# A change to a kernel

A Trainium2 kernel in raw Bass. Each change is traced through the code before it is run; then its result is given, and at the end why.

## The inputs

From the reference program:

~~~python
kernel_name = 'mk_lm_tower_d2_tok_ids512_r4_5a3b27'
~~~

The reference program's inputs, by name, type and shape:

~~~text
x: int32 [1, 2048]
L0_tok_conv_w: float32 [128, 8000, 3]
L0_attn_g: float32 [128]
L0_attn_W1: float32 [128, 128]
L0_attn_b1: float32 [128]
L0_attn_W2: float32 [128, 128]
L0_attn_b2: float32 [128]
L0_attn_dw_w: float32 [128, 128, 9]
L0_attn_dw_b: float32 [128]
L0_attn_pw_w: float32 [128, 128, 1]
L0_attn_pw_b: float32 [128]
L0_attn_Wi: float32 [128, 128]
L0_attn_bi: float32 [128]
L0_attn_Wr: float32 [128, 128]
L0_attn_br: float32 [128]
L0_attn_lam: float32 [128]
L0_attn_Wm1: float32 [128, 512]
L0_attn_bm1: float32 [512]
L0_attn_Wm2: float32 [512, 128]
L0_attn_bm2: float32 [128]
L0_ffn_Wg: float32 [128, 8]
L0_ffn_W1: float32 [8, 128, 128]
L0_ffn_b1: float32 [8, 128]
L0_ffn_W2: float32 [8, 128, 128]
L0_ffn_b2: float32 [8, 128]
L0_ffn_gamma: float32 [8, 128]
L0_ffn_beta: float32 [8, 128]
L1_attn_A: float32 [64, 64]
L1_attn_Bm: float32 [64, 128]
L1_attn_Cm: float32 [128, 64]
L1_attn_Dm: float32 [128, 128]
L1_attn_Wi: float32 [128, 128]
L1_attn_bi: float32 [128]
L1_attn_Wo: float32 [128, 128]
L1_attn_bo: float32 [128]
L1_attn_gamma: float32 [128]
L1_attn_beta: float32 [128]
L1_ffn_gate_w: float32 [16, 128]
L1_ffn_re_w1: float32 [16, 128, 512]
L1_ffn_re_b1: float32 [16, 512]
L1_ffn_re_w2: float32 [16, 512, 128]
L1_ffn_re_b2: float32 [16, 128]
L1_ffn_se_w1: float32 [2, 128, 512]
L1_ffn_se_b1: float32 [2, 512]
L1_ffn_se_w2: float32 [2, 512, 128]
L1_ffn_se_b2: float32 [2, 128]
~~~

## The kernel

This version passes the check below. Parts that the changes do not touch are left out, as marked.

~~~python
from contextlib import ExitStack
import concourse.bass as bass
from concourse import mybir
F32 = mybir.dt.float32
I32 = mybir.dt.int32
BF16 = mybir.dt.bfloat16
U32 = mybir.dt.uint32
ALU = mybir.AluOpType
ACT = mybir.ActivationFunctionType
AX = mybir.AxisListType
P = 128
T = 2048
NT = T // P
GT = 4
NG = NT // GT
GC = GT * P
TAPS0 = 3
K = 9
HALO = K // 2
MULT = 4
E0 = 8
E1 = 16
TOP1 = 4
SHARED = 2
ES = E1 + SHARED
FC = 4
NS = 64
LN_EPS = 1e-5
RMS_EPS = 1e-6
SQD = float(P) ** 0.5
SCAN_LEVELS = 7
POW_LEVELS = 4 + SCAN_LEVELS - 1
COLS = ["g", "b1", "b2", "dw_b", "pw_b", "bi", "br", "lam", "bm1_0", "bm1_1", "bm1_2", "bm1_3",
        "gamma", "beta"] + [f"moe_b1_{e}" for e in range(E0)]
ROW_BM2, ROW_BI, ROW_BO, ROW_B2, ROW_GAMMA = 0, 1, 2, 3, 3 + E0
ROWS = 3 + 2 * E0
FH = FC * P
XRING = 8
NACC = 4
RT = -(-(T * TOP1 // P + E1 - 1) // XRING) * XRING
LEAD = 3
GLEAD = 5
R_COMB = P
RW = P + E1
class BankQueue:
    def __init__(self, nc, ctx, name, banks, keys):
        self.banks = banks
        self.at = {key: n for n, key in enumerate(keys)}
        assert len(self.at) == len(keys)
        self.filled = ctx.enter_context(nc.semaphore(f"{name}_filled"))
        self.emptied = ctx.enter_context(nc.semaphore(f"{name}_emptied"))
        self.issued = 0
    def fill(self, pe, key):
        n = self.at[key]
        assert n == self.issued, (key, n, self.issued)
        self.issued += 1
        if n >= 2:
            pe.wait_ge(self.emptied, n - 1)
        return self.banks[n % 2]
    def full(self, eng, key):
        n = self.at[key]
        eng.wait_ge(self.filled, n + 1)
        return self.banks[n % 2]
    def taken(self, eng, key):
        eng.wait_ge(self.emptied, self.at[key] + 1)
def lm_tower_kernel(nc, ids, table, consts, cols, rows, attn_w, dw_w, wm1, wm2, moe_wg, moe_w1, moe_w2,
                    moe_beta, ssm_a, ssm_bT, ssm_c, ssm_d, ssm_wiT, ssm_woT, gate_wT, ffn_w1, ffn_w2, ffn_b1, ffn_b2,
                    consts_bf, slot_consts, rows_dram, sums_dram, out):
    with ExitStack() as ctx:
        def sb(name, shape, dt=F32):
            return ctx.enter_context(nc.sbuf_tensor(f"sb_{name}", shape, dt))
        def sem(name):
            return ctx.enter_context(nc.semaphore(name))
# ... lines 74 to 95 left out
        b1T = sb("b1T", [P, ES * FC])
# ... lines 97 to 101 left out
        def column(name):
            n = COLS.index(name)
            return col[:, n:n + 1]
        def spread_row(at, n=1):
            return row[:, at * P:(at + n) * P]
        tok = sb("tok", [P, NT + 2], I32)
# ... lines 108 to 151 left out
        chosen = sb("chosen", [P, NT, E1], BF16)
        rank = area_st[:, TOP1 * NT * E1:(TOP1 + 1) * NT * E1].rearrange("p (i e) -> p i e", i=NT)
        cnt = sb("cnt", [P, 6, E1])
        cnt_i = sb("cnt_i", [P, E1], I32)
# ... lines 156 to 174 left out
        pst = ctx.enter_context(nc.psum_tensor("pst", [P, 8, GC], F32))
        bank = [pst[:, b, :] for b in range(8)]
        G, I = range(NG), range(NT)
        tr = BankQueue(nc, ctx, "transposed", bank[0:2],
                       [("xT_a", g) for g in G] + [("xT_b", g) for g in G] + [("xT_c", g) for g in G]
                       + [("combT0", g) for g in G] + [("xT_d", g) for g in G] + [("uT", g) for g in G]
                       + [("xT_e", g) for g in G] + [("list",)] + [("combT1", g) for g in G])
        ma = BankQueue(nc, ctx, "for_act", bank[2:4],
                       [("l2", g) for g in G] + [(w, c) for c in G for w in ("r", "i")]
                       + [("hid0", g, e) for g in G for e in range(E0)]
                       + [("hid1", g, e, f) for g in G for e in range(SHARED) for f in range(FC)])
        mv_keys = [("woC",), ("woD",)]
        for i in range(NT):
            mv_keys += [("q", i)] + ([("pow", i)] if i < POW_LEVELS else [])
        mv_keys += [("l1", g) for g in G] + [(w, c) for c in G for w in ("z", "lx")]
        mv_keys += [("wm1", g, m) for g in G for m in range(MULT)]
        mv_keys += [("state", i) for i in I] + [("carry", k) for k in range(SCAN_LEVELS)]
        mq = BankQueue(nc, ctx, "for_dve", bank[4:6], mv_keys)
        tm_keys = [("pT", g) for g in G] + [("out0", g) for g in G] + [("logit0", g) for g in G]
        tm_keys += [("beta0", g) for g in G] + [("y0", i, half) for i in I for half in range(2)]
        tm_keys += [("hm", g) for g in G] + [("y_ssm", g) for g in G] + [("logit1", g) for g in G]
        tm_keys += [("y1", 0), ("y1", 1), ("rank",), ("y1", 2), ("y1", 3)]
        tm_keys += [("b2", g) for g in G]
        tm = BankQueue(nc, ctx, "token_major", bank[6:8], tm_keys)
        ld_const = sem("ld_const")
        ld_ids = sem("ld_ids")
        ld_ssm = sem("ld_ssm")
        ld_attn = sem("ld_attn")
        ld_moe = sem("ld_moe")
        ld_rows = sem("ld_rows")
        ld_shared = sem("ld_shared")
        ld_w1 = sem("ld_w1")
        ld_w2 = sem("ld_w2")
        gathered_in = [sem(f"gathered_in{n}") for n in range(XRING)]
# ... lines 209 to 225 left out
        dma_started = sem("dma_started")
        hid1_used = sem("hid1_used")
        total_ready = sem("total_ready")
        emb = [sem(f"emb{g}") for g in G]
# ... lines 230 to 237 left out
        ix_ready = sem("ix_ready")
        decay_ready = sem("decay_ready")
        prod_ready = sem("prod_ready")
        x1_ready = sem("x1_ready")
        ssq_ready = sem("ssq_ready")
        base_ready = sem("base_ready")
        gelu_ready = sem("gelu_ready")
        hid_ready = sem("hid_ready")
        centered = sem("centered")
        exp0_ready = sem("exp0_ready")
        gate0_dve = sem("gate0_dve")
        comb0_ready = sem("comb0_ready")
        y0_ready = sem("y0_ready")
        sq0_ready = sem("sq0_ready")
        ss0_ready = sem("ss0_ready")
        sd0_ready = sem("sd0_ready")
        v0_ready = sem("v0_ready")
        moe_ready = sem("moe_ready")
        hb_ready = sem("hb_ready")
        h2_base = sem("h2_base")
        exp1_dve = sem("exp1_dve")
        exp1_act = sem("exp1_act")
        comb1_ready = sem("comb1_ready")
        acc_ready = sem("acc_ready")
        out_done = sem("out_done")
        X_A, X_B, X_C, X_D, X_U, X_E = (NG * n for n in range(6))
        V_A, V_C, V_D, V_U, V_E = (NG * n for n in range(5))
        hid0 = work[:, 0:2 * E0 * GC].rearrange("p (s e c) -> p s e c", s=2, e=E0)
        hidm = work[:, 0:2 * MULT * GC].rearrange("p (s e c) -> p s e c", s=2, e=MULT)
        hid1 = late[:].rearrange("p s (e c) -> p s e c", e=FC)
        YR = 8
        def y_of(n):
            return early[:, 0:2, :].rearrange("p a (n c) -> p (a n) c", c=GC)[:, n % YR, :]
        def z_of(n):
            return early[:, 2:4, :].rearrange("p a (n c) -> p (a n) c", c=GC)[:, n % YR, :]
# ... lines 273 to 275 left out
        def routed_steps(eng, step, lead=LEAD):
            full = (RT - GLEAD - 1) // XRING
            for u in range(-lead, XRING):
                step(u, 0)
            with eng.Fori(1, full) as k:
                for u in range(XRING):
                    step(u, k)
            for u in range(XRING * full, RT):
                step(u, 0)
        block = ctx.enter_context(nc.Block())
        @block.sync
        def _(sp):
# ... lines 288 to 300 left out
            for dst, src in ((w_g0, moe_wg), (w_e1, moe_w1), (w_e2, moe_w2), (w_beta, moe_beta),
                             (w_g1, gate_wT), (w_b2, ffn_b2)):
                sp.dma_start(dst[:], src).then_inc(ld_moe, 16)
            for dst, src in ((b1T, ffn_b1), (tri, consts_bf[:, 0:P]), (ones, consts_bf[:, P:2 * P])):
                sp.dma_start(dst[:], src).then_inc(ld_shared, 16)
            sp.wait_ge(blank_ready, 1)
            sp.wait_ge(x_ready, NG)
            sp.dma_start(rows_dram[T:T + P, :], blank[:]).then_inc(blank_stored, 16)
            for a in range(NACC):
                sp.dma_start(sums_dram[a].rearrange("(n p) c -> p n c", p=P),
                             blank[:, 0:P].unsqueeze(1).to_broadcast([P, NT + 1, P])).then_inc(blank_stored, 16)
            sp.wait_ge(tm.filled, tm.at[("y0", NT - 1, 1)] + 1)
            sp.dma_start(w_sh1[:], ffn_w1[:, E1:ES, :]).then_inc(ld_shared, 16)
            sp.dma_start(w_sh2[:], ffn_w2[:, E1:ES, :]).then_inc(ld_shared, 16)
            sp.dma_start(w_e2_all[:], ffn_w2[:, 0:E1, :].rearrange("p e f -> p (e f)")).then_inc(ld_w2, 16)
            sp.wait_ge(moe_ready, NT)
# ... lines 317 to 330 left out
        def _(pool):
            steps = [0]
            def link(ins):
                steps[0] += 1
                ins.then_inc(pool_step, 1)
                pool.wait_ge(pool_step, steps[0])
            nc.gpsimd.memset(blank[:], 0.0).then_inc(blank_ready, 1)
            link(nc.gpsimd.memset(gathered[:, NT + 1, :], 0.0))
            pool.wait_ge(ld_ids, 16)
            for j in range(NT + 2):
                n = P - 1 if j == NT + 1 else P
                g = max(0, min((j - 2) // GT, NG - 1))
                pool.indirect_dma_start(
                    out=gathered[0:n, j, :], out_offset=None, in_=table,
                    in_offset=bass.IndirectOffsetOnAxis(ap=tok[0:n, j:j + 1], axis=0)).then_inc(emb[g], 16)
            pool.wait_ge(ld_rows, 16)
            for g in G:
                s = slice(g * GT, (g + 1) * GT)
                pool.wait_ge(x1_ready, g + 1)
                link(nc.gpsimd.tensor_tensor(h[:, s, :], h[:, s, :], skip[:, s, :], ALU.add))
                nc.gpsimd.tensor_tensor(
                    h[:, s, :], h[:, s, :],
                    spread_row(ROW_BM2).unsqueeze(1).to_broadcast([P, GT, P]), ALU.add).then_inc(base_ready, 1)
            for n in range(2 * NT):
                pool.wait_ge(y0_ready, n + 1)
                if n >= YR:
                    pool.wait_ge(moe_ready, (n - YR) // 2 + 1)
                nc.gpsimd.tensor_tensor(z_of(n), y_of(n), spread_row(ROW_GAMMA + 4 * (n % 2), 4),
                                        ALU.mult).then_inc(v0_ready, 1)
            for g in G:
                s = slice(g * GT, (g + 1) * GT)
                pool.wait_ge(x_ready, X_D + g + 1)
                nc.gpsimd.tensor_tensor(
                    h[:, s, :], h[:, s, :],
                    spread_row(ROW_BO).unsqueeze(1).to_broadcast([P, GT, P]), ALU.add).then_inc(h2_base, 1)
            pool.wait_ge(pos_ready, 1)
            for i in I:
                if i >= 4:
                    pool.wait_ge(list_done, i - 3)
                for k in range(TOP1):
                    ins = nc.gpsimd.tensor_scalar(tile_hot[:, i % 4, k, :], tile_no, stile[:, k, i:i + 1],
                                                  id1[:, i:i + 1], ALU.is_equal, ALU.mult)
                ins.then_inc(tile_hot_ready, 1)
            pool.wait_ge(rows_stored, 16)
            pool.wait_ge(blank_stored, 16 * (1 + NACC))
            def gather_rows(n, k):
                pool.wait_ge(ids_ready, n + 1 + k * XRING)
                if n >= XRING or not isinstance(k, int):
                    pool.wait_ge(ry_emptied, n + 1 - XRING + k * XRING)
                pool.sem_inc(dma_started, 1)
                pool.indirect_dma_start(
                    out=xin[:, n % XRING, :], out_offset=None, in_=rows_dram,
                    in_offset=bass.IndirectOffsetOnAxis(ap=ids_in[:, n % XRING:n % XRING + 1], axis=0)
                    ).then_inc(gathered_in[n % XRING], 16)
            def add_rows(n, k):
                a = n % NACC
                pool.wait_ge(ry_emptied, n + 1 + k * XRING)
                if n >= NACC or not isinstance(k, int):
                    pool.wait_ge(summed[a], 16 * (n // NACC + k * (XRING // NACC)))
                pool.sem_inc(dma_started, 1)
                pool.indirect_dma_start(
                    out=sums_dram[a],
                    out_offset=bass.IndirectOffsetOnAxis(ap=ids_in[:, n % XRING:n % XRING + 1], axis=0),
                    in_=yout[:, a, :], in_offset=None, compute_op=ALU.add).then_inc(summed[a], 16)
            def step(s, k):
                if s + GLEAD < RT and s + GLEAD >= 0:
                    gather_rows(s + GLEAD, k)
                if s >= 0:
                    add_rows(s, k)
            routed_steps(pool, step, GLEAD)
        @block.scalar
        def _(act):
            def root(first, g):
                s = slice(g * GT, (g + 1) * GT)
                act.wait_ge(var_ready, first + g + 1)
                if first == V_A:
                    nc.scalar.activation(nrm[:, s], mv[:, s, 1], ACT.Sqrt, scale=float(P))
                nc.scalar.activation(std[:, s], mv[:, s, 1], ACT.Sqrt, bias=eps_ln).then_inc(std_ready, 1)
            def take_xT(key, g, scale=None, bias=None):
                src = tr.full(act, (key, g))
                dst = xT[:, g * GC:(g + 1) * GC]
                if scale is None:
                    nc.scalar.copy(dst, src).then_inc(tr.emptied, 1)
                elif bias is None:
                    nc.scalar.activation(dst, src, ACT.Copy, scale=scale).then_inc(tr.emptied, 1)
                else:
                    nc.scalar.activation(dst, src, ACT.Identity, scale=scale, bias=bias).then_inc(tr.emptied, 1)
            eps_ln = LN_EPS
            act.wait_ge(ld_const, 64)
# ... lines 420 to 427 left out
            for g in G:
                src = ma.full(act, ("l2", g))
                nc.scalar.activation(gl[:, g * GC:(g + 1) * GC], src, ACT.Gelu,
                                     bias=column("b2")).then_inc(ma.emptied, 1)
            for c in G:
                for key, dst, b in (("r", rg, "br"), ("i", ig, "bi")):
                    src = ma.full(act, (key, c))
                    nc.scalar.activation(dst[:, c * GC:(c + 1) * GC], src, ACT.Sigmoid,
                                         bias=column(b)).then_inc(ma.emptied, 1)
            ma.taken(act, ("i", NG - 1))
            act.wait_ge(lam_dve, 4)
            nc.scalar.activation(ra[:], rg[:], ACT.Exp, scale=lamv[:, 8:9]).then_inc(decay_ready, 1)
            nc.scalar.activation(rb[:], rg[:], ACT.Exp, scale=lamv[:, 9:10]).then_inc(decay_ready, 1)
            act.wait_ge(decay_ready, 2)
            nc.scalar.activation(rb[:], rb[:], ACT.Sqrt, scale=-1.0, bias=1.0).then_inc(decay_ready, 1)
            for g in G:
                act.wait_ge(x1_ready, g + 1)
# ... lines 445 to 453 left out
            for g in G:
                for m in range(MULT):
                    n = g * MULT + m
                    src = mq.full(act, ("wm1", g, m))
                    if n >= 2:
                        act.wait_ge(hid_ready, n - 1)
                    nc.scalar.activation(zc[:, n % 2, :], src, ACT.Gelu,
                                         bias=column(f"bm1_{m}")).then_inc(gelu_ready, 1)
            for g in G:
                root(V_C, g)
# ... lines 464 to 467 left out
            for g in G:
                src = tr.full(act, ("combT0", g))
                nc.scalar.copy(combT[0:E0, g * GC:(g + 1) * GC], src[0:E0, :]).then_inc(tr.emptied, 1)
            def hidden0(g):
                if g >= 2:
                    act.wait_ge(tm.filled, tm.at[("y0", (g - 1) * GT - 1, 1)] + 1)
                for e in range(E0):
                    src = ma.full(act, ("hid0", g, e))
                    nc.scalar.activation(hid0[:, g % 2, e, :], src, ACT.Relu,
                                         bias=column(f"moe_b1_{e}")).then_inc(ma.emptied, 1)
            def squares(i):
                for half in range(2):
                    act.wait_ge(y0_ready, 2 * i + half + 1)
                    y = y_of(2 * i + half)
                    for q in range(4):
                        e = 4 * half + q
                        ins = nc.scalar.activation(sq[:, half, q * P:(q + 1) * P], y[:, q * P:(q + 1) * P],
                                                   ACT.Square, accum_out=ss[:, i, e:e + 1])
                ins.then_inc(sq0_ready, 1)
                act.wait_ge(sq0_ready, i + 1)
                nc.scalar.activation(ss[:, i, :], ss[:, i, :], ACT.Sqrt, scale=1.0 / P,
                                     bias=eps_ln).then_inc(sd0_ready, 1)
            hidden0(0)
            for g in G:
                if g + 1 < NG:
                    hidden0(g + 1)
                for i in range(g * GT, (g + 1) * GT):
                    squares(i)
            for g in G:
                root(V_D, g)
            for g in G:
                take_xT("xT_d", g)
            for g in G:
                root(V_U, g)
            for g in G:
                take_xT("uT", g, scale=column("gamma"), bias=column("beta"))
            for g in G:
                root(V_E, g)
            for g in G:
                take_xT("xT_e", g)
            act.wait_ge(exp1_dve, 1)
            nc.scalar.activation(lg1[:], lg1[:], ACT.Exp).then_inc(exp1_act, 1)
            act.wait_ge(exp1_dve, 2)
            nc.scalar.activation(top[:, :, 0:TOP1], top[:, :, 0:TOP1], ACT.Exp).then_inc(exp1_act, 1)
            act.wait_ge(ld_shared, 80)
            for g in G:
                for e in range(SHARED):
                    n = g * SHARED + e
                    if g and e < SHARED - 1:
                        act.wait_ge(hid1_used, g)
                    elif g:
                        act.wait_ge(tm.filled, tm.at[("y1", g - 1)] + 1)
                    for f in range(FC):
                        b = (E1 + e) * FC + f
                        src = ma.full(act, ("hid1", g, e, f))
                        nc.scalar.activation(hid1[:, n % 2, f, :], src, ACT.Gelu,
                                             bias=b1T[:, b:b + 1]).then_inc(ma.emptied, 1)
            src = tr.full(act, ("list",))
            nc.scalar.copy(list_f[:], src[:, 0:RT]).then_inc(tr.emptied, 1)
            for g in G:
                src = tr.full(act, ("combT1", g))
                nc.scalar.copy(combT[:, g * GC:(g + 1) * GC], src[0:ES, :]).then_inc(tr.emptied, 1)
            act.wait_ge(slot_ready, 1)
            def step(s, k):
                n = s + 1
                if n < 0 or n >= RT:
                    return
                at = k * XRING + n
                act.wait_ge(rt_filled, at + 1)
                e = act.value_load(expert_of[0:1, bass.ds(at, 1)], min_val=0, max_val=E1 - 1)
                for f in range(FC):
                    ins = nc.scalar.activation(hT[:, n % 2, f, :], bank[4 + n % 2][:, f * P:(f + 1) * P],
                                               ACT.Gelu, bias=b1T[:, bass.ds(e * FC + f, 1)])
                ins.then_inc(rt_emptied, 1)
            routed_steps(act, step)
        @block.vector
        def _(dve):
            steps = [0]
            def mark(ins):
                steps[0] += 1
                ins.then_inc(dve_step, 1)
            def settle():
                dve.wait_ge(dve_step, steps[0])
            def link(ins):
                mark(ins)
                settle()
            def stats(src, g):
                for i in range(g * GT, (g + 1) * GT):
                    ins = nc.vector.bn_stats(bn[:, i, :], src[:, i, :])
                link(ins)
                for i in range(g * GT, (g + 1) * GT):
                    ins = nc.vector.bn_aggr(mv[:, i, :], bn[:, i, :])
                ins.then_inc(var_ready, 1)
            def normalise(src, dst, first, g, scale=None, signal=True):
                s = slice(g * GT, (g + 1) * GT)
                if scale is None:
                    dve.wait_ge(std_ready, first + g + 1)
                    link(nc.vector.reciprocal(rstd[:, s], std[:, s]))
                    scale = rstd
                for i in range(g * GT, (g + 1) * GT):
                    ins = nc.vector.tensor_scalar(dst[:, i, :], src[:, i, :], mv[:, i, 0:1],
                                                  scale[:, i:i + 1], ALU.subtract, ALU.mult)
                if signal:
                    ins.then_inc(x_ready, 1)
                else:
                    mark(ins)
            def copy_out(queue, key, dst, rows=P, width=GC):
                src = queue.full(dve, key)
                nc.vector.tensor_copy(dst, src[0:rows, 0:width]).then_inc(queue.emptied, 1)
            dve.wait_ge(ld_const, 64)
            mark(nc.vector.memset(lpad[:, 0:HALO], 0.0))
            mark(nc.vector.memset(lpad[:, HALO + T:], 0.0))
            mark(nc.vector.memset(carry[:, 0:1], 0.0))
            link(nc.vector.memset(comb[:, :, E1:ES], 1.0 / SHARED))
            dve.wait_ge(ld_const, 64)
            lam = column("lam")
# ... lines 584 to 670 left out
            for g in G:
                for m in range(MULT):
# ... lines 673 to 675 left out
                    if m == 0 and g >= 2:
                        dve.wait_ge(tm.filled, tm.at[("out0", g - 2)] + 1)
                    mark(nc.vector.scalar_tensor_tensor(
                        out=hidm[:, g % 2, m, :], in0=src, scalar=column(f"bm1_{m}"), in1=zc[:, n % 2, :],
# ... lines 680 to 683 left out
            for g in G:
                s = slice(g * GT, (g + 1) * GT)
                dve.wait_ge(base_ready, g + 1)
                src = tm.full(dve, ("out0", g)).rearrange("p (i f) -> p i f", i=GT)
                nc.vector.tensor_tensor(h[:, s, :], src, h[:, s, :], ALU.add).then_inc(tm.emptied, 1)
            dve.wait_ge(ld_moe, 96)
# ... lines 690 to 698 left out
            for g in G:
                tm.taken(dve, ("out0", g))
                stats(h, g)
            for g in G:
                normalise(h, xn, V_C, g)
            for g in G:
                src = tm.full(dve, ("logit0", g))[:, 0:GT * E0].rearrange("p (i e) -> p i e", i=GT)
                nc.vector.tensor_copy(lg0[:, g * GT:(g + 1) * GT, :], src).then_inc(tm.emptied, 1)
            tm.taken(dve, ("logit0", NG - 1))
            for i in I:
                mark(nc.vector.max(top[:, i, :], lg0[:, i, :]))
# ... lines 710 to 719 left out
            def one_hot(dst, tmp, k, weight, n, keep=None):
                out_ = dst if k == 0 else tmp
                io = iota[:, 0:n].unsqueeze(1).to_broadcast([P, NT, n])
                hit = out_ if keep is None else keep
                link(nc.vector.tensor_tensor(hit, io, topf[:, :, k:k + 1].to_broadcast([P, NT, n]), ALU.is_equal))
                link(nc.vector.tensor_tensor(out_, hit, weight.to_broadcast([P, NT, n]), ALU.mult))
                if k:
                    link(nc.vector.tensor_tensor(dst, dst, tmp, ALU.add))
            comb0 = comb[:, :, 0:E0]
            for k in range(2):
                one_hot(comb0, hot[:, :, 0:E0], k, sm[:, 2 + k, :].unsqueeze(2), E0)
            dve.sem_inc(comb0_ready, 1)
            for g in G:
                s = slice(g * GT, (g + 1) * GT)
                src = tm.full(dve, ("beta0", g)).rearrange("p (i f) -> p i f", i=GT)
                nc.vector.tensor_tensor(h[:, s, :], src, h[:, s, :], ALU.add).then_inc(tm.emptied, 1)
            tm.taken(dve, ("beta0", NG - 1))
            def take_y(n):
                if n >= YR:
                    dve.wait_ge(sd0_ready, (n - YR) // 2 + 1)
                    dve.wait_ge(v0_ready, n - YR + 1)
                src = tm.full(dve, ("y0", n // 2, n % 2))
                nc.vector.tensor_tensor(y_of(n), src, spread_row(ROW_B2 + 4 * (n % 2), 4),
                                        ALU.add).then_inc(tm.emptied, 1)
                tm.taken(dve, ("y0", n // 2, n % 2))
                dve.sem_inc(y0_ready, 1)
            def add_tiles(i):
                dve.wait_ge(sd0_ready, i + 2)
                dve.wait_ge(v0_ready, 2 * (i + 2))
                link(nc.vector.reciprocal(sc[:, i:i + 2, :], ss[:, i:i + 2, :]))
                link(nc.vector.tensor_tensor(sc[:, i:i + 2, :], sc[:, i:i + 2, :], comb[:, i:i + 2, 0:E0], ALU.mult))
                for e in range(E0):
                    for t in (i, i + 1):
                        z = z_of(2 * t + e // 4)[:, (e % 4) * P:(e % 4 + 1) * P]
                        if e:
                            dve.wait_ge(dve_step, steps[0] - 1)
                        mark(nc.vector.scalar_tensor_tensor(out=h[:, t, :], in0=z, scalar=sc[:, t, e:e + 1],
                                                            in1=h[:, t, :], op0=ALU.mult, op1=ALU.add))
                settle()
                dve.sem_inc(moe_ready, 2)
            for i in range(0, NT + 2, 2):
                if i < NT:
                    for n in range(2 * i, 2 * i + 4):
                        take_y(n)
                if i >= 2:
                    add_tiles(i - 2)
                    if i % GT == 0:
                        stats(h, i // GT - 1)
            for g in G:
                normalise(h, xn, V_D, g)
            for g in G:
                s = slice(g * GT, (g + 1) * GT)
                src = tm.full(dve, ("hm", g)).rearrange("p (i f) -> p i f", i=GT)
                nc.vector.tensor_tensor(skip[:, s, :], src,
                                        spread_row(ROW_BI).unsqueeze(1).to_broadcast([P, GT, P]),
                                        ALU.add).then_inc(tm.emptied, 1)
                tm.taken(dve, ("hm", g))
                stats(skip, g)
            for g in G:
                normalise(skip, xn, V_U, g)
# ... lines 780 to 783 left out
            settle()
            dve.sem_inc(gate0_dve, 1)
            for k in range(SCAN_LEVELS):
                w = P - 2 ** k
                src = mq.full(dve, ("carry", k))
                nc.vector.tensor_tensor(carry[:, 1 + 2 ** k:P + 1], carry[:, 1 + 2 ** k:P + 1],
                                        src[0:NS, 0:w], ALU.add).then_inc(mq.emptied, 1)
                mq.taken(dve, ("carry", k))
            for g in G:
                s = slice(g * GT, (g + 1) * GT)
                dve.wait_ge(h2_base, g + 1)
                src = tm.full(dve, ("y_ssm", g)).rearrange("p (i f) -> p i f", i=GT)
                nc.vector.tensor_tensor(h[:, s, :], src, h[:, s, :], ALU.add).then_inc(tm.emptied, 1)
                tm.taken(dve, ("y_ssm", g))
                stats(h, g)
            def take_shared(g):
                s = slice(g * GT, (g + 1) * GT)
                src = tm.full(dve, ("y1", g)).rearrange("p (i f) -> p i f", i=GT)
                nc.vector.scalar_tensor_tensor(out=h[:, s, :], in0=src, scalar=1.0 / SHARED, in1=h[:, s, :],
                                               op0=ALU.mult, op1=ALU.add).then_inc(tm.emptied, 1)
            for g in G:
                normalise(h, xn, V_E, g)
            for g in G:
                src = tm.full(dve, ("logit1", g))[:, 0:GT * E1].rearrange("p (i e) -> p i e", i=GT)
                nc.vector.tensor_copy(lg1[:, g * GT:(g + 1) * GT, :], src).then_inc(tm.emptied, 1)
            tm.taken(dve, ("logit1", NG - 1))
            link(nc.vector.tensor_reduce(sm[:, 0, :], lg1[:], AX.X, ALU.max))
            nc.vector.tensor_tensor(lg1[:], lg1[:], sm[:, 0, :].unsqueeze(2).to_broadcast([P, NT, E1]),
# ... lines 812 to 825 left out
            nc.vector.tensor_tensor(top[:, :, 0:TOP1], top[:, :, 0:TOP1],
                                    sm[:, 2, :].unsqueeze(2).to_broadcast([P, NT, TOP1]),
                                    ALU.subtract).then_inc(exp1_dve, 1)
            dve.wait_ge(exp1_act, 2)
            link(nc.vector.tensor_reduce(sm[:, 3, :], top[:, :, 0:TOP1], AX.X, ALU.add))
            link(nc.vector.reciprocal(sm[:, 3, :], sm[:, 3, :]))
            link(nc.vector.tensor_tensor(top[:, :, 0:TOP1], top[:, :, 0:TOP1],
                                         sm[:, 3, :].unsqueeze(2).to_broadcast([P, NT, TOP1]), ALU.mult))
            comb1 = comb[:, :, 0:E1]
            for k in range(TOP1):
                one_hot(comb1, hot[:], k, top[:, :, k:k + 1], E1, choice[:, k])
            dve.sem_inc(comb1_ready, 1)
            take_shared(0)
            link(nc.vector.tensor_tensor(hot[:], choice[:, 0], choice[:, 1], ALU.add))
            link(nc.vector.tensor_tensor(hot[:], hot[:], choice[:, 2], ALU.add))
            nc.vector.tensor_tensor(chosen[:], hot[:], choice[:, 3], ALU.add).then_inc(chosen_ready, 1)
            nc.vector.tensor_copy(x_row[:, :, R_COMB:], comb[:, :, 0:E1]).then_inc(rows_ready, 1)
            mark(nc.vector.memset(cnt[:, 5, :], 1.0))
            take_shared(1)
            src = tm.full(dve, ("rank",))
            mark(nc.vector.tensor_copy(rank[:], src[:, 0:NT * E1].rearrange("p (i e) -> p i e", i=NT)))
            nc.vector.tensor_scalar(cnt[:, 0, :], src[:, NT * E1:NT * E1 + E1], float(P - 1), None,
                                    ALU.add).then_inc(tm.emptied, 1)
            tm.taken(dve, ("rank",))
            link(nc.vector.tensor_copy(cnt_i[:], cnt[:, 0, :]))
            link(nc.vector.tensor_scalar(cnt_i[:], cnt_i[:], P.bit_length() - 1, None, ALU.arith_shift_right))
            link(nc.vector.tensor_copy(cnt[:, 1, :], cnt_i[:]))
            link(nc.vector.tensor_tensor_scan(cnt[:, 2, :], cnt[:, 5, :], cnt[:, 1, :], 0.0, ALU.mult, ALU.add))
            link(nc.vector.tensor_tensor(cnt[:, 3, :], cnt[:, 2, :], cnt[:, 1, :], ALU.subtract))
            link(nc.vector.tensor_scalar(cnt[:, 4, :], cnt[:, 3, :], float(P), None, ALU.mult))
            link(nc.vector.tensor_tensor(rank[:], rank[:], cnt[:, 4, :].unsqueeze(1).to_broadcast([P, NT, E1]),
                                         ALU.add))
            for k in range(TOP1):
                mark(nc.vector.tensor_tensor(choice[:, k], choice[:, k], rank[:], ALU.mult))
            settle()
            link(nc.vector.tensor_reduce(slot_f[:], choice[:], AX.X, ALU.add))
            link(nc.vector.tensor_copy(slot[:], slot_f[:]))
            link(nc.vector.tensor_scalar(slot_bits[:], slot[:], P.bit_length() - 1, None, ALU.arith_shift_right))
            mark(nc.vector.tensor_copy(stile[:], slot_bits[:]))
            settle()
            nc.vector.scalar_tensor_tensor(out=spos[:], in0=stile[:], scalar=-float(P), in1=slot_f[:],
                                           op0=ALU.mult, op1=ALU.add).then_inc(pos_ready, 1)
            dve.wait_ge(pos_ready, 1)
            for i in I:
                if i >= 4:
                    dve.wait_ge(list_done, i - 3)
                for k in range(TOP1):
                    ins = nc.vector.tensor_scalar(pos_hot[:, i % 4, k, :], pos_no, spos[:, k, i:i + 1], None,
                                                  ALU.is_equal)
                ins.then_inc(pos_hot_ready, 1)
                if i == NT // 2:
                    take_shared(2)
            link(nc.vector.tensor_tensor(past[:], tile_no[0:1, :].unsqueeze(2).to_broadcast([1, RT, E1]),
                                         cnt[0:1, 2, :].unsqueeze(1).to_broadcast([1, RT, E1]), ALU.is_ge))
            link(nc.vector.tensor_reduce(expert_f[:], past[:], AX.X, ALU.add))
            link(nc.vector.tensor_scalar(expert_of[:], expert_f[:], float(E1 - 1), None, ALU.min))
            tr.taken(dve, ("list",))
            link(nc.vector.tensor_scalar(unused[:], list_f[:], 0.0, spare1, ALU.is_equal, ALU.mult))
            link(nc.vector.scalar_tensor_tensor(out=list_f[:], in0=list_f[:], scalar=-1.0, in1=unused[:],
                                                op0=ALU.add, op1=ALU.add))
            nc.vector.tensor_copy(slot_list[:], list_f[:]).then_inc(slot_ready, 1)
            take_shared(3)
            for g in G:
                s = slice(g * GT, (g + 1) * GT)
                src = tm.full(dve, ("b2", g)).rearrange("p (i f) -> p i f", i=GT)
                nc.vector.tensor_tensor(h[:, s, :], src, h[:, s, :], ALU.add).then_inc(tm.emptied, 1)
            tm.taken(dve, ("b2", NG - 1))
            dve.wait_ge(slot_ready, 1)
            def step(s, k):
# ... lines 895 to 928 left out
        def _(pe):
            def mm(out_, lhsT, rhs, start=True, stop=True):
                return nc.tensor.matmul(out_, lhsT, rhs, start=start, stop=stop)
            def transpose_group(key, g, first):
                pe.wait_ge(x_ready, first + g + 1)
                dst = tr.fill(pe, (key, g))
                for j in range(GT):
                    ins = nc.tensor.transpose(dst[:, j * P:(j + 1) * P], xn[:, g * GT + j, :], ident[:])
                ins.then_inc(tr.filled, 1)
            pe.wait_ge(ld_ssm, 96)
            A, AT = w_a[:, 0:NS], w_a[:, NS:2 * NS]
# ... lines 940 to 943 left out
            for i in I:
# ... lines 945 to 947 left out
                if i < POW_LEVELS:
                    if i:
                        mq.taken(pe, ("pow", i - 1))
                    N, NT_ = (A, AT) if i == 0 else (powers[:, i, 0:NS], powers[:, i, NS:2 * NS])
# ... lines 952 to 958 left out
            for g in G:
                tr.taken(pe, ("xT_a", g))
                x = xT[:, g * GC:(g + 1) * GC]
                mm(mq.fill(pe, ("l1", g)), w_attn[:, 0, :], x).then_inc(mq.filled, 1)
                mm(ma.fill(pe, ("l2", g)), w_attn[:, 1, :], x).then_inc(ma.filled, 1)
            mq.taken(pe, ("l1", NG - 1))
            for c in G:
# ... lines 966 to 972 left out
                x = lx[:, c * GC:(c + 1) * GC]
                mm(ma.fill(pe, ("r", c)), w_attn[:, 4, :], x).then_inc(ma.filled, 1)
                mm(ma.fill(pe, ("i", c)), w_attn[:, 3, :], x).then_inc(ma.filled, 1)
            for g in G:
                pe.wait_ge(prod_ready, g + 1)
# ... lines 978 to 1008 left out
            def combine_transposed(key, n, ready):
                pe.wait_ge(ready, 1)
                for g in G:
                    dst = tr.fill(pe, (key, g))
                    for j in range(GT):
                        ins = nc.tensor.transpose(dst[0:n, j * P:(j + 1) * P], comb[:, g * GT + j, 0:n], ident[:])
                    ins.then_inc(tr.filled, 1)
            def weighted_rows(key, ckey, n, w):
                for g in G:
                    tr.taken(pe, (ckey, g))
                    dst = tm.fill(pe, (key, g))
                    for j in range(GT):
                        i = g * GT + j
                        ins = mm(dst[:, j * P:(j + 1) * P], combT[0:n, i * P:(i + 1) * P], w[:])
                    ins.then_inc(tm.filled, 1)
            def hidden0(g):
                for e in range(E0):
                    mm(ma.fill(pe, ("hid0", g, e)), w_e1[:, e, :],
                       xT[:, g * GC:(g + 1) * GC]).then_inc(ma.filled, 1)
            combine_transposed("combT0", E0, comb0_ready)
            weighted_rows("beta0", "combT0", E0, w_beta)
# ... lines 1030 to 1081 left out
            for g in G:
# ... lines 1083 to 1087 left out
                ins.then_inc(tm.filled, 1)
            def hidden1(g, e):
                for f in range(FC):
                    mm(ma.fill(pe, ("hid1", g, e, f)), w_sh1[:, e, f * P:(f + 1) * P],
                       xT[:, g * GC:(g + 1) * GC]).then_inc(ma.filled, 1)
            def ranks():
                pe.wait_ge(chosen_ready, 1)
                dst = tm.fill(pe, ("rank",))
                mm(dst[:, 0:NT * E1], tri[:], chosen[:].rearrange("p i e -> p (i e)"), True, False)
                for d in range(1, NT):
                    mm(dst[:, d * E1:NT * E1], ones[:], chosen[:, 0:NT - d, :].rearrange("p i e -> p (i e)"),
                       False, d == NT - 1)
                for i in I:
                    ins = mm(dst[:, NT * E1:(NT + 1) * E1], ones[:], chosen[:, i, :], i == 0, i == NT - 1)
                ins.then_inc(tm.filled, 1)
            def list_tiles(lo, hi):
                for i in range(lo, hi):
                    dst = tr.fill(pe, ("list",)) if i == 0 else tr.banks[tr.at[("list",)] % 2]
                    pe.wait_ge(pos_hot_ready, i + 1)
                    pe.wait_ge(tile_hot_ready, i + 1)
                    for k in range(TOP1):
                        ins = mm(dst[:, 0:RT], pos_hot[:, i % 4, k, :], tile_hot[:, i % 4, k, :],
                                 i == 0 and k == 0, i == NT - 1 and k == TOP1 - 1)
                    ins.then_inc(tr.filled if i == NT - 1 else list_done, 1)
            pe.wait_ge(ld_shared, 80)
            hidden1(0, 0)
            for g in G:
                dst = tm.fill(pe, ("y1", g))
                for e in range(SHARED):
                    n = g * SHARED + e
                    if n + 1 < SHARED * NG:
                        hidden1((n + 1) // SHARED, (n + 1) % SHARED)
                    ma.taken(pe, ("hid1", g, e, FC - 1))
                    for j in range(GT):
                        for f in range(FC):
                            ins = nc.tensor.matmul(
                                dst[:, j * P:(j + 1) * P], hid1[:, n % 2, f, j * P:(j + 1) * P],
                                w_sh2[:, e, f * P:(f + 1) * P], start=(e == 0 and j == 0 and f == 0),
                                stop=(e == SHARED - 1 and j == GT - 1 and f == FC - 1), skip_group_check=True)
                    if e < SHARED - 1:
                        ins.then_inc(hid1_used, 1)
                        if g == NG - 1:
                            list_tiles(6, NT)
                ins.then_inc(tm.filled, 1)
                if g == 1:
                    ranks()
                if g == 2:
                    list_tiles(0, 6)
            combine_transposed("combT1", ES, comb1_ready)
            weighted_rows("b2", "combT1", ES, w_b2)
            for q in (tr, ma, mq, tm):
                pe.wait_ge(q.emptied, len(q.at))
            pe.wait_ge(ld_w1, 16)
            pe.wait_ge(ld_w2, 16)
            pe.wait_ge(slot_ready, 1)
            loaded = {}
            def expert(n, k):
                if (n, id(k)) not in loaded:
                    loaded[n, id(k)] = pe.value_load(expert_of[0:1, bass.ds(n + k * XRING, 1)],
                                                     min_val=0, max_val=E1 - 1)
                return loaded[n, id(k)]
            def free(emptied, n, k):
                if n >= 2 or not isinstance(k, int):
                    pe.wait_ge(emptied, n - 1 + k * XRING)
            def step(s, k):
# ... lines 1153 to 1165 left out
                if 0 <= n < RT:
                    pe.wait_ge(rh_emptied, n + 1 + k * XRING)
                    free(rt_emptied, n, k)
                    for f in range(FC):
                        ins = nc.tensor.transpose(bank[4 + n % 2][:, f * P:(f + 1) * P],
                                                  hpre[:, n % 2, f * P:(f + 1) * P], ident[:])
                    ins.then_inc(rt_filled, 1)
                n = s
                if n >= 0:
                    e = expert(n, k)
                    pe.wait_ge(rt_emptied, n + 1 + k * XRING)
                    free(ry_emptied, n, k)
                    for f in range(FC):
                        ins = mm(bank[6 + n % 2][:, 0:P], hT[:, n % 2, f, :],
                                 w_e2_all[:, bass.ds(e * FH + f * P, P)], f == 0, f == FC - 1)
                    ins.then_inc(ry_filled, 1)
            routed_steps(pe, step)
def kernel(**inputs):
# ... lines 1184 to 1199 left out
    numbers = np.concatenate([np.arange(T).reshape(P, NT) + 1, T + 1 + np.arange(P)[:, None],
                              np.tile(np.arange(P), (P, 1)), np.tile(np.arange(RT), (P, 1))], axis=1)
# ... lines 1202 to 1235 left out
    args = [nc.dram_tensor(f"in_{k}", a.shape, mybir.dt.from_np(a.dtype), kind="ExternalInput").ap()
            for k, a in arrays.items()]
    args.append(nc.dram_tensor("rows", (T + P, RW), F32, kind="Internal").ap())
    args.append([nc.dram_tensor(f"sums{a}", (T + P, P), F32, kind="Internal").ap() for a in range(NACC)])
    args.append(nc.dram_tensor("out", (1, T, P), F32, kind="ExternalOutput").ap())
# ... lines 1241 to 1244 left out
~~~

## The check

Each version is built for the chip and then run in the instruction-level simulator with its race detector on. The run must end, and the outputs must be finite and agree with the reference within bounds. A version can fail by a data race, a semaphore race, a deadlock, NaN or inf, wrong values, a read of memory that it has not written, or a refusal by the build. The simulator fills memory that was never written with NaN and refuses most reads of bytes that still belong to an earlier tile.

## Change 1, to the kernel above

~~~diff
--- before.py
+++ after.py
@@ -193,7 +193,7 @@
         tm_keys = [("pT", g) for g in G] + [("out0", g) for g in G] + [("logit0", g) for g in G]
         tm_keys += [("beta0", g) for g in G] + [("y0", i, half) for i in I for half in range(2)]
         tm_keys += [("hm", g) for g in G] + [("y_ssm", g) for g in G] + [("logit1", g) for g in G]
-        tm_keys += [("y1", 0), ("y1", 1), ("rank",), ("y1", 2), ("y1", 3)]
+        tm_keys += [("y1", 0), ("rank",), ("y1", 1), ("y1", 2), ("y1", 3)]
         tm_keys += [("b2", g) for g in G]
         tm = BankQueue(nc, ctx, "token_major", bank[6:8], tm_keys)
         ld_const = sem("ld_const")
@@ -247,9 +247,7 @@
         exp0_ready = sem("exp0_ready")
         gate0_dve = sem("gate0_dve")
         comb0_ready = sem("comb0_ready")
-        y0_ready = sem("y0_ready")
         sq0_ready = sem("sq0_ready")
-        ss0_ready = sem("ss0_ready")
         sd0_ready = sem("sd0_ready")
         v0_ready = sem("v0_ready")
         moe_ready = sem("moe_ready")
@@ -352,7 +350,7 @@
                     h[:, s, :], h[:, s, :],
                     spread_row(ROW_BM2).unsqueeze(1).to_broadcast([P, GT, P]), ALU.add).then_inc(base_ready, 1)
             for n in range(2 * NT):
-                pool.wait_ge(y0_ready, n + 1)
+                tm.taken(pool, ("y0", n // 2, n % 2))
                 if n >= YR:
                     pool.wait_ge(moe_ready, (n - YR) // 2 + 1)
                 nc.gpsimd.tensor_tensor(z_of(n), y_of(n), spread_row(ROW_GAMMA + 4 * (n % 2), 4),
@@ -477,7 +475,7 @@
                                          bias=column(f"moe_b1_{e}")).then_inc(ma.emptied, 1)
             def squares(i):
                 for half in range(2):
-                    act.wait_ge(y0_ready, 2 * i + half + 1)
+                    tm.taken(act, ("y0", i, half))
                     y = y_of(2 * i + half)
                     for q in range(4):
                         e = 4 * half + q
@@ -505,23 +503,27 @@
                 root(V_E, g)
             for g in G:
                 take_xT("xT_e", g)
+            def hidden1(g, e):
+                n = g * SHARED + e
+                if g and e < SHARED - 1:
+                    act.wait_ge(hid1_used, g)
+                elif g:
+                    act.wait_ge(tm.filled, tm.at[("y1", g - 1)] + 1)
+                for f in range(FC):
+                    b = (E1 + e) * FC + f
+                    src = ma.full(act, ("hid1", g, e, f))
+                    nc.scalar.activation(hid1[:, n % 2, f, :], src, ACT.Gelu,
+                                         bias=b1T[:, b:b + 1]).then_inc(ma.emptied, 1)
+            act.wait_ge(ld_shared, 80)
             act.wait_ge(exp1_dve, 1)
             nc.scalar.activation(lg1[:], lg1[:], ACT.Exp).then_inc(exp1_act, 1)
+            hidden1(0, 0)
             act.wait_ge(exp1_dve, 2)
             nc.scalar.activation(top[:, :, 0:TOP1], top[:, :, 0:TOP1], ACT.Exp).then_inc(exp1_act, 1)
-            act.wait_ge(ld_shared, 80)
-            for g in G:
+            hidden1(0, 1)
+            for g in range(1, NG):
                 for e in range(SHARED):
-                    n = g * SHARED + e
-                    if g and e < SHARED - 1:
-                        act.wait_ge(hid1_used, g)
-                    elif g:
-                        act.wait_ge(tm.filled, tm.at[("y1", g - 1)] + 1)
-                    for f in range(FC):
-                        b = (E1 + e) * FC + f
-                        src = ma.full(act, ("hid1", g, e, f))
-                        nc.scalar.activation(hid1[:, n % 2, f, :], src, ACT.Gelu,
-                                             bias=b1T[:, b:b + 1]).then_inc(ma.emptied, 1)
+                    hidden1(g, e)
             src = tr.full(act, ("list",))
             nc.scalar.copy(list_f[:], src[:, 0:RT]).then_inc(tr.emptied, 1)
             for g in G:
@@ -741,8 +743,6 @@
                 src = tm.full(dve, ("y0", n // 2, n % 2))
                 nc.vector.tensor_tensor(y_of(n), src, spread_row(ROW_B2 + 4 * (n % 2), 4),
                                         ALU.add).then_inc(tm.emptied, 1)
-                tm.taken(dve, ("y0", n // 2, n % 2))
-                dve.sem_inc(y0_ready, 1)
             def add_tiles(i):
                 dve.wait_ge(sd0_ready, i + 2)
                 dve.wait_ge(v0_ready, 2 * (i + 2))
@@ -755,16 +755,16 @@
                             dve.wait_ge(dve_step, steps[0] - 1)
                         mark(nc.vector.scalar_tensor_tensor(out=h[:, t, :], in0=z, scalar=sc[:, t, e:e + 1],
                                                             in1=h[:, t, :], op0=ALU.mult, op1=ALU.add))
+                    if e % 2 == 1 and i + 2 < NT:
+                        take_y(2 * (i + 2) + e // 2)
                 settle()
                 dve.sem_inc(moe_ready, 2)
-            for i in range(0, NT + 2, 2):
-                if i < NT:
-                    for n in range(2 * i, 2 * i + 4):
-                        take_y(n)
-                if i >= 2:
-                    add_tiles(i - 2)
-                    if i % GT == 0:
-                        stats(h, i // GT - 1)
+            for n in range(4):
+                take_y(n)
+            for i in range(0, NT, 2):
+                add_tiles(i)
+                if (i + 2) % GT == 0:
+                    stats(h, i // GT)
             for g in G:
                 normalise(h, xn, V_D, g)
             for g in G:
@@ -835,13 +835,12 @@
             for k in range(TOP1):
                 one_hot(comb1, hot[:], k, top[:, :, k:k + 1], E1, choice[:, k])
             dve.sem_inc(comb1_ready, 1)
-            take_shared(0)
             link(nc.vector.tensor_tensor(hot[:], choice[:, 0], choice[:, 1], ALU.add))
             link(nc.vector.tensor_tensor(hot[:], hot[:], choice[:, 2], ALU.add))
             nc.vector.tensor_tensor(chosen[:], hot[:], choice[:, 3], ALU.add).then_inc(chosen_ready, 1)
             nc.vector.tensor_copy(x_row[:, :, R_COMB:], comb[:, :, 0:E1]).then_inc(rows_ready, 1)
             mark(nc.vector.memset(cnt[:, 5, :], 1.0))
-            take_shared(1)
+            take_shared(0)
             src = tm.full(dve, ("rank",))
             mark(nc.vector.tensor_copy(rank[:], src[:, 0:NT * E1].rearrange("p (i e) -> p i e", i=NT)))
             nc.vector.tensor_scalar(cnt[:, 0, :], src[:, NT * E1:NT * E1 + E1], float(P - 1), None,
@@ -873,8 +872,9 @@
                     ins = nc.vector.tensor_scalar(pos_hot[:, i % 4, k, :], pos_no, spos[:, k, i:i + 1], None,
                                                   ALU.is_equal)
                 ins.then_inc(pos_hot_ready, 1)
-                if i == NT // 2:
-                    take_shared(2)
+                if i == 3:
+                    take_shared(1)
+            take_shared(2)
             link(nc.vector.tensor_tensor(past[:], tile_no[0:1, :].unsqueeze(2).to_broadcast([1, RT, E1]),
                                          cnt[0:1, 2, :].unsqueeze(1).to_broadcast([1, RT, E1]), ALU.is_ge))
             link(nc.vector.tensor_reduce(expert_f[:], past[:], AX.X, ALU.add))
@@ -1126,12 +1126,12 @@
                                 stop=(e == SHARED - 1 and j == GT - 1 and f == FC - 1), skip_group_check=True)
                     if e < SHARED - 1:
                         ins.then_inc(hid1_used, 1)
-                        if g == NG - 1:
+                        if g == 2:
                             list_tiles(6, NT)
                 ins.then_inc(tm.filled, 1)
+                if g == 0:
+                    ranks()
                 if g == 1:
-                    ranks()
-                if g == 2:
                     list_tiles(0, 6)
             combine_transposed("combT1", ES, comb1_ready)
             weighted_rows("b2", "combT1", ES, w_b2)
~~~

### Trace

1. Hunks in order.
 - `tm_keys`: `("rank",)` moves from after `("y1", 1)` to after `("y1", 0)`; bank parity changes for rank and y1 1.
 - `y0_ready` and `ss0_ready` are removed; Pool and ACT wait on `tm.emptied` through `tm.taken`.
 - ACT: `hidden1` becomes a function; (0,0) goes between the two Exps, and the `ld_shared` wait moves up.
 - DVE: `take_y` loses its self-wait and sem_inc, and is called inside `add_tiles`; the driving loop is rewritten.
 - DVE: `take_shared(0)`, (1) and (2) move around rank and the pos_hot loop.
 - PE: `ranks()` runs after g=0, `list_tiles(0, 6)` after g=1, `list_tiles(6, NT)` inside g=2.

2. Do the PE fills still follow the key order asserted by `assert n == self.issued`? PE fills y1 0 (g=0), rank (after g=0), y1 1, y1 2, y1 3, then b2. The list has the same order. On tr, the list is filled after xT_e and before combT1, as its key list says. The assert holds.

3. Are the new bank pairs safe? Call y1 0 index n. Then rank is n+1, y1 1 n+2, y1 2 n+3, y1 3 n+4 and b2 0 n+5. `pe.wait_ge(self.emptied, n - 1)` makes y1 1 wait for y1 0's emptying, y1 2 for rank, y1 3 for y1 1, and b2 0 for y1 2. DVE empties in order 0, rank, 1, 2, 3: `take_shared(0)` before `tm.full(dve, ("rank",))`, (1) at `i == 3`, (2) after the loop, (3) before b2. The counts name the right keys, and each refill waits for the read of that bank.

4. Accumulation bits: y1 starts only at `e == 0 and j == 0 and f == 0`. `list_tiles(6, NT)` now stands inside y1 2's open group. It writes a tr bank (0 or 1), y1 a tm bank (6 or 7). The Trainium skill's page on PSUM limits a first matmul's clearing to its own 2 KiB bank and quadrants, so neither group disturbs the other. The rank bank's second start clears bits only; the first group there has ended and its data stays. Nothing is lost.

5. Can the rank and list chain deadlock? PE needs `chosen_ready` after y1 0. DVE reaches chosen without a y1 wait, since `take_shared(0)` now comes later. DVE then takes y1 0, which PE filled before `ranks()`, and then rank. In the pos loop i=0..3 need no `list_done`; at i=3 DVE has already signalled pos_hot_ready, then waits for y1 1. PE fills y1 1 needing, on tm, only y1 0 emptied, and does so before `list_tiles(0, 6)`. Tiles 0..5 need pos_hot_ready 6; DVE i=4 and 5 need list_done 1 and 2. Then i=9 needs 6, available; i=10 needs 7, from tile 6 in g=2. PE enters g=2 needing rank emptied, done. The last i=15 needs list_done 12; tiles 6..14 supply it. DVE has no tm wait from i=4 to 15, so PE never starves there. Pool's tile_hot loop has the same counts and no tm wait. No cycle.

6. ACT against this: hidden1(0,0) waits `exp1_dve` 1, (0,1) waits 2. PE's `hidden1(0, 1)` stalls on ma until ACT empties; DVE's second exp1_dve needs exp1_act 1, issued before hidden1(0,0) (lines 812 to 825 are partly left out). hidden1(0,0) needs PE's `hidden1(0, 0)`, issued before y1 0. For g=1: hid1_used 1 and y1 0 filled; for g=2: hid1_used 2 and y1 1 filled; for g=3: hid1_used 3, incremented before `list_tiles(6, NT)`, and y1 2 filled. Slot n%2: n=2 over n=0 by hid1_used, n=3 over n=1 by y1 0's fill. `tm.at` takes the moved rank into account. The skill states that matmuls complete in program order, so these increments cover the earlier reads.

7. Is the end consistent? ACT takes the list after hidden1(3,1), which needs y1 2 filled; PE's y1 3 needs y1 1 emptied, done at i=3. DVE waits `tr.taken` list after `take_shared(2)`, then takes y1 3. PE's combT1 1 needs the list emptied by ACT, and b2 1 needs y1 3 emptied by DVE. Each is reached.
 b2's add reads h written by take_shared: b2 0 filled implies y1 2 emptied, b2 1 implies y1 3 emptied, so the adds are ordered by semaphores too.

8. The `ld_shared` 80 wait moved ahead of ACT's first Exp: five transfers, 5*16=80, the last two gated on the last y0 fill, long past. It closes.
 hidden1(0,0) now writes `late` with only exp1_dve 1 seen. That follows DVE's logit1 copies and reduction, hence all of xT_e and the scan. The other tenants of `late` are partly left out; nothing printed uses it then.

9. y0: does `tm.emptied` prove the write of y? The increment rides on `nc.vector.tensor_tensor(y_of(n), ...)` itself, so completion covers PSUM read and SBUF write. DVE passed `tm.taken(dve, ("beta0", NG - 1))`, so earlier keys are counted; later ones only add from the same engine. Pool and ACT wait index+1, right for each half.

10. Slot reuse: y8 in add_tiles(2), e=1: n=2*4+0=8, waits sd0 1 and v0 1, both readers of y0. At i=0 n=4..7, at i=12 n=28..31, at i=14 none. All 32 are taken once. z is in other planes of `early`; Pool z8 waits moe_ready 1, given as 2 after add_tiles(0). The chain wait `steps[0] - 1` counts marks only, and take_y makes none, so the h chain is unaltered.

11. Does the later take_y starve ACT? add_tiles(i) first waits sd0 i+2, v0 2(i+2), needing tiles up to i+1, taken in the previous call (0 and 1 by the prologue). For i=4, ACT runs hidden0(2) before squares(4); it needs tile 3 filled, and y7 was taken in add_tiles(0). DVE now stalls where formerly it had already taken two more tiles, so PE must issue hidden0(g+1) before y0 of group g: ACT needs hidden0(1) before squares(0). That PE loop lies in left-out lines 1030 to 1081. ACT's one-group-ahead order matches such a loop, but the printed lines do not prove it.

12. `stats`: i=2,6,10,14 give i//4=0,1,2,3, each after `settle()` of its four tiles. Right group, right values. No reference to `y0_ready` remains in printed lines.

13. Forecast: no printed fault. Riskiest is the reordered rank/list handshake, closed by `if i == 3: take_shared(1)` preceding the first list_done wait. What remains is a possible deadlock through the unseen PE y0 loop or an overlay in `late`. A pass is expected.

Verdict before the run: it passes the check (chance of passing: 87 in 100).

### Result

The version passed the check.

## Why change 1 passed

A near version deadlocked:

~~~text
DeadlockException: Deadlock detected!
simulate(): machine quiescent with 21 timeline(s) still parked — deadlock:
  core 0 I-1209: parked on SemWait { wait: SyncWait { sync_type: semaphore, id: 102, ant_name: Some("for_act_filled"), wait_mode: sem_ge_imm, wait_value: Some(69), wait_reg: None }, receive_overhead_ns: 8 }
  core 0 I-357: parked on SemWait { wait: SyncWait { sync_type: semaphore, id: 133, ant_name: Some("ids_ready"), wait_mode: sem_ge_imm, wait_value: Some(1), wait_reg: None }, receive_overhead_ns: 8 }
[cut]
~~~

From that version to this one:

~~~diff
--- before.py
+++ after.py
@@ -873,6 +873,7 @@
                                                   ALU.is_equal)
                 ins.then_inc(pos_hot_ready, 1)
-                if i in (3, 11):
-                    take_shared(1 + i // 8)
+                if i == 3:
+                    take_shared(1)
+            take_shared(2)
             link(nc.vector.tensor_tensor(past[:], tile_no[0:1, :].unsqueeze(2).to_broadcast([1, RT, E1]),
                                          cnt[0:1, 2, :].unsqueeze(1).to_broadcast([1, RT, E1]), ALU.is_ge))
~~~

The place most easily broken is DVE's `take_shared(2)` against PE's `list_tiles(6, NT)`, which now runs inside `g == 2`, before y1 2's `ins.then_inc(tm.filled, 1)`. PE needs `pos_hot_ready` up to 16 to leave that call. DVE must therefore issue all 16 pos_hot steps before it waits for y1 2; the line `take_shared(2)` after the loop ensures it. `take_shared(1)` at `i == 3` is harmless: y1 1 is filled before either `list_tiles` call.

The near version called `take_shared(1 + i // 8)` at i = 3 and 11. At 11 DVE waits for y1 2 with `pos_hot_ready` at 12, while PE's tile 12 waits for 13: a cycle, by the code.

The message's visible lines fit. In `ma`, 44 keys precede hid1, so `for_act_filled` 69 is ("hid1", 3, 0, 0), which PE fills only after `list_tiles(6, NT)`. That is likely ACT. The `ids_ready` 1 wait is likely Pool's first gather, past its tile_hot loop. The DVE and PE waits are in the part cut.

In the kernel before the change, `take_shared(2)` at `i == NT // 2` was safe because `list_tiles(6, NT)` ran in the last group, after y1 2 was filled.

On a chip. No chip run of this version is shown, and a pass in the simulator leaves that open.

The trace in hindsight. The forecast was right. Step 5 decided it: "DVE has no tm wait from i=4 to 15" is exactly what the near version broke at i = 11. One claim proves false: step 13 credits the handshake to `take_shared(1)` at `i == 3`, a call that the near version also made at i = 3 and still deadlocked. The line that the near run shows to be needed is the placement of `take_shared(2)`, which step 5 covers without naming it. Steps 6, 8 and 11 leaned on left-out lines: DVE's wait for `exp1_act` ahead of its second `exp1_dve`, the tenants of `late`, and PE's y0 loop. The pass settles those doubts for the simulator only.

To carry over. When a producer's work is moved inside an open accumulation group, check that the consumer's wait for that group's result comes after every signal the moved work still needs from that consumer.
